# A change to a kernel

A Trainium2 kernel in raw Bass. Each change is traced through the code before it is run; then its result is given, and at the end why.

## The inputs

From the reference program:

~~~python
kernel_name = 'mk_adaln_ffn_d1_seqx_r2_b56b73'
~~~

The reference program's inputs, by name, type and shape:

~~~text
x: float32 [16, 512, 512]
fside_Bx1x1024x16_0: float32 [16, 1, 512, 16]
cond_1024: float32 [16, 512]
L0_cond_W: float32 [512, 512]
L0_cond_fc_bias: float32 [512]
L0_ffn_w_router: float32 [512, 16]
L0_ffn_b_router: float32 [16]
L0_ffn_w1: float32 [2048, 512]
L0_ffn_b1: float32 [2048]
L0_ffn_w2: float32 [512, 2048]
L0_ffn_b2: float32 [512]
~~~

## The kernel

This version passes the check below. Parts that the changes do not touch are left out, as marked.

~~~python
from contextlib import ExitStack
import concourse.bass as bass
from concourse import mybir
P = 128
NB = 16
NTOK = 512
D = 512
NE = 16
KC = D // P
TOPK = 4
ROWS = NB * NTOK
TILE = 512
FULL = (ROWS * TOPK - NE * (TILE - 1) + TILE - 1) // TILE
HALF = TILE // 2
HALVES = (ROWS * TOPK - FULL * TILE + NE * (HALF - 1)) // HALF
NTILE = FULL + (HALVES + 1) // 2
SLOTS = 4 * NB
# ... lines 18 to 24 stand in the diff
NSUM = ROWS // SUM
ZP = 6 * RANK
# ... lines 27 to 32 stand in the diff
AX = mybir.AxisListType
F32 = mybir.dt.float32
F32R = mybir.dt.float32r
BF16 = mybir.dt.bfloat16
I32 = mybir.dt.int32
LOWRANK_SCALE = 1.0 / (512 * 16)
HI, LO = 0, 1
def unlocked_by(j):
    return (j + 19) // 4 - 1 if j < FULL else NB
def chunks(j):
# ... lines 43 to 48 stand in the diff
        if 1 <= s <= SLOTS:
            batch[s - 1] = n
            n += 1
        if 0 <= s - LAG + 1 < NTILE:
            for c in range(chunks(s - LAG + 1)):
                tile[s - LAG + 1, c] = n
# ... lines 55 to 57 left out
def rows_in(j):
    return sum(16 * (experts(i) + 1) for i in range(j % 2, j + 1, 2))
def per_half(j):
    return sum(experts(i) for i in range(j + 1))
def adaln_ffn(nc, xT, xrow, fvT, fuT, cond, fc, wT, wrT, br, w1T, b1T, w2T, b2R, outT):
    with ExitStack() as ctx:
        def sb(name, shape, dt):
            return ctx.enter_context(nc.sbuf_tensor(name, shape, dt))
        def sem(name):
            return ctx.enter_context(nc.semaphore(name))
        xg = nc.dram_tensor("xg", (LREG * NE, W), F32, kind="Internal").ap()
        yt = nc.dram_tensor("yt", (ROWS * TOPK, D), F32, kind="Internal").ap()
        table = nc.dram_tensor("table", (P, 8), I32, kind="Internal").ap()
        gbd = nc.dram_tensor("gbd", (NB, D), F32, kind="Internal").ap()
        w1f = sb("w1f", [P, NE, D], F32)
        w2f = sb("w2f", [P, NE, D], F32)
        w1c = sb("w1c", [P, 2, D], F32R)
        w2c = sb("w2c", [P, 2, D], F32R)
        w2l = sb("w2l", [P, NE, D], F32R)
        xs = sb("xs", [P, 2, KC, 2, NTOK], F32R)
        stx = sb("stx", [P, 4, D], F32)
        grow = sb("grow", [P, 2, 4, W], F32)
        gsb = sb("gsb", [P, KC, 2, TILE], F32R)
        gr = sb("gr", [P, 2, 4, W], F32)
        ys = sb("ys", [P, 2, 4, D], F32)
        hv = sb("hv", [P, TILE], F32)
        hh = sb("hh", [P, TILE], F32R)
        hl = sb("hl", [P, TILE], F32R)
        fu = sb("fu", [ZB, D], F32)
# ... lines 87 to 90 left out
        base = sb("base", [P, NE], BF16)
        tokid = sb("tokid", [P, SLOTS], I32)
# ... lines 93 to 100 left out
        top = sb("top", [P, 4, 8], F32)
        rep = sb("rep", [P, 4, NE + 4], F32)
        keep = sb("keep", [P, 4, NE], BF16)
# ... lines 104 to 110 stand in the diff
        tpair = sb("tpair", [NE, 2], BF16)
        tpos = sb("tpos", [NE, 1], I32)
        tval = sb("tval", [NE, 2, 4], I32)
        thalf = sb("thalf", [NE, 2], I32)
        hoff = sb("hoff", [NE, 2], F32)
        tzero = sb("tzero", [P, 2, 4], I32)
        tabi = sb("tabi", [P, 2, 2, 4], I32)
        order = sb("order", [P, 2], I32)
        above = sb("above", [P, 4, TOPK - 1], F32)
# ... lines 120 to 122 left out
        ids = sb("ids", [P, 6, 4], I32)
        lay = [ctx.enter_context(nc.psum_tensor(f"lay{c}", [P, 512], F32)) for c in range(2)]
        trn = [ctx.enter_context(nc.psum_tensor(f"trn{c}", [P, 512], F32)) for c in range(2)]
        hid = ctx.enter_context(nc.psum_tensor("hid", [P, 512], F32))
        rps = ctx.enter_context(nc.psum_tensor("rps", [P, 512], F32))
        yps = [ctx.enter_context(nc.psum_tensor(f"yps{c}", [P, 512], F32)) for c in range(2)]
        lgs = rep[:, :, 0:NE]
        over, slot, stop8 = lexp, lsub, top
        wrf = ys[:, 1, 0, 0:KC * NE].rearrange("p (k e) -> p k e", k=KC)
        fcr = ys[0:NE, 0, 0, :]
        gb = ys[0:NE, 0, 1, :]
        wst = gr[:, 0, :, 0:D]
        spare, ebase, cnt, fold, fnew, isnew, tover, tdif, twice, tsec, tnum, tskip = (
# ... lines 136 to 139 left out
        uw = w2l[0:ZB, 12, :]
        zs = w2l[0:ZB, 13, :]
        vw = w2l[:, 14, 0:KC * 6 * RANK].rearrange("p (k a h r) -> p k a h r", k=KC, a=3, h=2)
# ... lines 143 to 149 stand in the diff
        xin = ([grow[:, n, 2 * m:2 * m + 2, 0:D] for n in range(2) for m in range(2)]
               + [w2f[:, 2 * m:2 * m + 2, :] for m in range(8)]
               + [w1f[:, 2 * m:2 * m + 2, :] for m in range(8)])
        early = 12
        gri = gr[:, :, :, :].bitcast(I32)
        s_w = [sem(f"s_w_{k}") for k in range(KC)]
# ... lines 156 to 163 stand in the diff
        s_last = [sem(f"s_last_{n}") for n in range(2)]
        s_gr = [sem(f"s_gr_{n}") for n in range(2)]
        g_z, g_id, g_up, g_tok, g_k = (sem(n) for n in ("g_z", "g_id", "g_up", "g_tok", "g_k"))
        p_z, p_w, p_r, p_lt, p_rk, p_cnt, p_pos, p_tn, p_f1, p_y = (
            sem(n) for n in ("p_z", "p_w", "p_r", "p_lt", "p_rk", "p_cnt", "p_pos", "p_tn", "p_f1", "p_y"))
        a_wh, a_xh, a_v, a_u, a_z, a_gel, a_exp, a_wr, a_tn, a_hv, a_hh, a_w1, a_w2, a_p2, a_one, a_y = (
            sem(n) for n in ("a_wh", "a_xh", "a_v", "a_u", "a_z", "a_gel", "a_exp", "a_wr", "a_tn", "a_hv", "a_hh",
                             "a_w1", "a_w2", "a_p2", "a_one", "a_y"))
        v_c, v_gb, v_wl, v_xl, v_v, v_u, v_z, v_wr, v_tn, v_id, v_lg, v_k, v_sub, v_keep, v_ms = (
            sem(n) for n in ("v_c", "v_gb", "v_wl", "v_xl", "v_v", "v_u", "v_z", "v_wr", "v_tn", "v_id", "v_lg",
                             "v_k", "v_sub", "v_keep", "v_ms"))
        v_sv, v_macc, v_ix, v_ta, v_tb, v_hl, v_w1, v_w2, v_p2, v_y, v_one, v_cnt, v_sum = (
            sem(n) for n in ("v_sv", "v_macc", "v_ix", "v_ta", "v_tb", "v_hl", "v_w1", "v_w2", "v_p2", "v_y", "v_one", "v_cnt", "v_sum"))
        block = ctx.enter_context(nc.Block())
        @block.sync
        def _(sp):
            def load_x(s):
                if s >= 4:
                    sp.wait_ge(v_xl, s - 3)
                sp.dma_start(stx[:, s % 4, :], xT[s]).then_inc(s_x[s % 4], 16)
# ... lines 184 to 187 left out
            def load_u(b):
# ... lines 189 to 193 left out
                sp.dma_start(fu[ZP:ZB, :], gbd[b:b + 1, :].broadcast_to([2, D])).then_inc(s_fu, 16)
# ... lines 195 to 204 left out
            sp.wait_ge(v_c, 1)
# ... lines 206 to 212 left out
            def load_tile(j):
                b = unlocked_by(j)
                if j >= FULL:
                    sp.wait_ge(s_tb, 16 * (NB + 2))
                    b = NB - 1
                else:
                    sp.wait_ge(s_tb, 16 * (b + 1))
                n, size = (experts(j), HALF) if j >= FULL else (1, TILE)
                at = []
# ... lines 222 to 230 stand in the diff
                    sp.wait_ge(v_wl, KC)
                else:
                    sp.wait_ge(p_tn, TURN_TILE[j - 2, 3] + 1)
                    sp.wait_ge(v_id, j - 1)
                    sp.wait_ge(v_w1, per_half(j - 2))
                for h in range(n):
                    sp.dma_start(gr[:, j % 2, size // P * h:size // P * (h + 1), :], xg[bass.DynSlice(at[h], size), :].rearrange(
# ... lines 238 to 240 left out
            def load_sum(i):
# ... lines 242 to 244 left out
                sp.dma_start(xin[i % n], xrow[i * SUM:(i + 1) * SUM, :].rearrange(
                    "(p h) d -> p h d", p=P)).then_inc(s_xr[i % n], 16)
            def load_parts(i):
                sp.dma_start(yin[i % len(yin)], yt[i * SUM * TOPK:(i + 1) * SUM * TOPK, :].rearrange(
                    "(p r) d -> p r d", p=P)).then_inc(s_yin[i % len(yin)], 16)
            for s in range(LAG + NTILE):
                b, q = divmod(s, 4)
                j = s - LAG
                if s + 8 < SLOTS:
                    load_x(s + 8)
                if q == 2 and b + 1 < NB:
                    load_u(b + 1)
                if q == 2 and b + 2 < NB:
                    load_v(b + 2)
                if 2 <= s < 2 + NE:
                    sp.dma_start(w1f[:, s - 2, :], w1T[s - 2]).then_inc(s_ws, 16)
# ... lines 261 to 268 stand in the diff
                if s == SLOTS + 16:
                    sp.wait_ge(p_tn, TURN_BATCH[SLOTS - 1] + 1)
                    sp.wait_ge(v_ix, NB)
                    sp.wait_ge(v_p2, NE)
                    sp.wait_ge(v_w2, PRE)
                if SLOTS + 16 <= s < SLOTS + 16 + early:
                    load_sum(s - SLOTS - 16)
            sp.wait_ge(v_w1, per_half(NTILE - 1))
            for i in range(early, len(xin)):
                load_sum(i)
# ... lines 279 to 286 stand in the diff
                                 "(p r) d -> p r d", p=P)[:, 4 * h:4 * h + 4, :]).then_inc(s_last[h], 16)
            for i in range(len(yin)):
                load_parts(i)
            for i in range(NSUM - 1):
# ... lines 291 to 293 left out
                elif i + len(yin) == NSUM - 1:
                    for h in range(2):
                        load_last(h)
                sp.dma_start(outT[i * SUM:(i + 1) * SUM, :].rearrange("(p h) d -> p h d", p=P),
                             ys[:, i // 2 % 2, i % 2 * 2:i % 2 * 2 + 2, :]).then_inc(s_out[i % 4], 16)
# ... lines 299 to 301 left out
            for h in range(2):
                sp.wait_ge(v_sum, 2 * i + 2 * h + 2)
                sp.dma_start(outT[i * SUM:(i + 1) * SUM, :].rearrange("(p h) d -> p h d", p=P)[:, h, :],
                             ys[:, i // 2 % 2, i % 2 * 2 + h, :]).then_inc(s_last[h], 16)
# ... lines 306 to 310 left out
        def _(pool):
            pool.memset(idf[:, :], 0.0).then_inc(g_z, 1)
            pool.memset(upper[:, :], 0.0).then_inc(g_z, 1)
            pool.memset(base[:, :], 0.0).then_inc(g_z, 1)
            pool.memset(tzero[:, :, 0:2], 0).then_inc(g_z, 1)
            pool.memset(tzero[:, :, 2:4], HALF).then_inc(g_z, 1)
            pool.wait_ge(g_z, 5)
            pool.affine_select(out=idf[:, :], in_=idf[:, :], compare_op=ALU.not_equal, fill=1.0, base=0,
# ... lines 319 to 332 stand in the diff
            pool.iota(twice[:, :], [[0, 1]], base=2 * 96, channel_multiplier=2,
                      allow_small_or_imprecise_dtypes=True).then_inc(g_k, 1)
            pool.iota(hoff[:, :], [[HALF, 2]], base=0, channel_multiplier=0,
                      allow_small_or_imprecise_dtypes=True).then_inc(g_k, 1)
            pool.iota(lim[:, :], [[LREG, NE]], base=LREG, channel_multiplier=0,
                      allow_small_or_imprecise_dtypes=True).then_inc(g_k, 1)
            pool.iota(order[:, :], [[1, 2]], base=0, channel_multiplier=2).then_inc(g_k, 1)
            def place_rows(b, q):
                pool.wait_ge(v_ix, b + 1)
                j = 4 * (b - RING + 3) - 1
                if j >= 0:
                    pool.wait_ge(s_gr[j % 2], 32 * (j // 2 + 1))
# ... lines 345 to 352 stand in the diff
                    pool.wait_ge(s_t0, 16)
                else:
                    pool.wait_ge(s_tb, 16 * n)
                if n < NB:
                    pool.indirect_dma_start(out=table, out_offset=bass.IndirectOffsetOnAxis(ap=tpos[:, 0:1], axis=0),
                                            in_=tval[:, :, :].rearrange("e h f -> e (h f)"),
                                            in_offset=None).then_inc(s_tb, 16)
                    return
                for h in range(2):
                    pool.indirect_dma_start(out=table.rearrange("r (h f) -> (r h) f", h=2),
                                            out_offset=bass.IndirectOffsetOnAxis(ap=thalf[:, h:h + 1], axis=0),
                                            in_=tval[:, h, :], in_offset=None).then_inc(s_tb, 16)
            def send(j, c):
                if c % 2 == 0:
                    pool.wait_ge(a_y, 2 * j + c // 2 + 1)
                else:
# ... lines 369 to 387 stand in the diff
            r = [act.alloc_register(f"r_act{n}") for n in range(6)]
            def split_w(k):
                act.wait_ge(s_w[k], 16)
                act.activation(wls[:, k, HI, :], wst[:, k, :], ACT.Copy).then_inc(a_wh, 1)
            def split_x(s):
# ... lines 393 to 396 left out
                act.activation(xs[:, b % 2, :, HI, q * P:(q + 1) * P],
                               stx[:, q, :].rearrange("p (k t) -> p k t", k=KC), ACT.Copy).then_inc(a_xh, 1)
            def split_v(b):
# ... lines 400 to 402 left out
                act.activation(vw[:, :, :, HI, :], fv[:, :, :].unsqueeze(2).broadcast_to([P, KC, 3, RANK]),
                               ACT.Copy).then_inc(a_v, 1)
            def split_u(b):
# ... lines 406 to 408 left out
                act.activation(uw[:, :], fu[:, :], ACT.Copy).then_inc(a_u, 1)
            def split_z(b):
                act.wait_ge(p_z, b + 1)
                if b > 0:
                    act.wait_ge(p_w, 4 * b)
# ... lines 414 to 423 stand in the diff
                if s >= 2:
                    act.wait_ge(p_r, s // 2)
                act.activation(gsa[:, :, HI, h * P:(h + 1) * P],
                               trn[n % 2][:, :].rearrange("p (k t) -> p k t", k=KC), ACT.Copy).then_inc(a_tn, 1)
            def take_tile(j, c):
# ... lines 429 to 432 left out
                act.activation(gsb[:, :, HI, c * P:(c + 1) * P],
                               trn[n % 2][:, :].rearrange("p (k t) -> p k t", k=KC), ACT.Copy).then_inc(a_tn, 1)
            def split_w1(j, h):
# ... lines 436 to 444 left out
                act.activation(w1x[h][:, HI, :], w1f[:, bass.DynSlice(e, 1), :].rearrange("p a d -> p (a d)"),
                               ACT.Copy).then_inc(a_w1, 1)
                return e
            def presplit_w2(e):
                act.wait_ge(p_w, SLOTS)
                act.activation(w2h[:, e, :], w2f[:, e, :], ACT.Copy).then_inc(a_p2, 1)
            def hidden(j, e):
# ... lines 452 to 454 left out
                n = TILE if j < FULL else HALF
                for h in range(len(e)):
                    act.activation(hv[:, h * n:(h + 1) * n], hid[:, h * n:(h + 1) * n], ACT.Relu,
                                   bias=b1c[:, bass.DynSlice(e[h], 1)]).then_inc(a_hv, 1)
            def split_hidden(j):
# ... lines 460 to 462 left out
                n = chunks(j) * P
                act.activation(hh[:, 0:n], hv[:, 0:n], ACT.Copy).then_inc(a_hh, 1)
            def split_w2(j, e):
                if j > 0:
                    act.wait_ge(p_y, 4 * j)
                act.activation(w2c[:, HI, :], w2f[:, bass.DynSlice(e, 1), :].rearrange("p a d -> p (a d)"),
                               ACT.Copy).then_inc(a_w2, 1)
# ... lines 470 to 478 stand in the diff
            for s in range(4):
                split_x(s)
# ... lines 481 to 484 left out
            act.activation(zs[ZP:ZB, :], hv[ZP:ZB, :], ACT.Copy).then_inc(a_one, 1)
            expert = {}
            for s in range(LAG + NTILE + 1):
                b, q = divmod(s, 4)
                j = s - LAG
                if q == 0 and b < NB:
                    split_z(b)
                if s + 4 < SLOTS:
                    split_x(s + 4)
                if q == 1 and b + 1 < NB:
# ... lines 495 to 497 left out
                if q == 2 and 1 <= b <= NB:
                    act.wait_ge(v_sub, b)
                    act.activation(lexp[:, :, :], lsub[:, :, :], ACT.Exp).then_inc(a_exp, 1)
                if s < SLOTS:
                    gelu(s)
                if s == 1:
                    act.wait_ge(s_br, 48)
                    act.activation(wrs[:, :, 0:NE], wrf, ACT.Copy).then_inc(a_wr, 1)
# ... lines 506 to 526 left out
        def _(dve):
            chain = [0]
            def step(ins):
                chain[0] += 1
                ins.then_inc(v_k, 1)
                dve.wait_ge(v_k, chain[0])
# ... lines 533 to 542 left out
            def split_x(s):
                b, q = divmod(s, 4)
                cols = slice(q * P, (q + 1) * P)
                dve.wait_ge(a_xh, s + 1)
                dve.tensor_tensor(xs[:, b % 2, :, LO, cols], stx[:, q, :].rearrange("p (k t) -> p k t", k=KC),
                                  xs[:, b % 2, :, HI, cols].bitcast(F32), ALU.subtract).then_inc(v_xl, 1)
# ... lines 549 to 560 left out
            def take_batch(s):
                n, h = TURN_BATCH[s], s % 2
                dve.wait_ge(a_tn, n + 1)
                dve.tensor_tensor(gsa[:, :, LO, h * P:(h + 1) * P],
                                  trn[n % 2][:, :].rearrange("p (k t) -> p k t", k=KC),
                                  gsa[:, :, HI, h * P:(h + 1) * P].bitcast(F32), ALU.subtract).then_inc(v_tn, 1)
            def take_tile(j, c):
                n = TURN_TILE[j, c]
                dve.wait_ge(a_tn, n + 1)
                dve.tensor_tensor(gsb[:, :, LO, c * P:(c + 1) * P],
                                  trn[n % 2][:, :].rearrange("p (k t) -> p k t", k=KC),
                                  gsb[:, :, HI, c * P:(c + 1) * P].bitcast(F32), ALU.subtract).then_inc(v_tn, 1)
# ... lines 573 to 579 stand in the diff
                                       last, ALU.is_gt))
                step(dve.tensor_reduce(kth[:, :], above[:, :, :], AX.X, ALU.add))
                if j < FULL:
                    dve.tensor_tensor(ids[:, j % 6, :], kth[:, :], gri[:, j % 2, :, D], ALU.add).then_inc(v_id, 1)
                    return
                chain[0] += 1
                dve.tensor_tensor(idd[:, :], kth[:, :], gri[:, j % 2, :, D], ALU.add).then_inc(v_k, 1)
# ... lines 587 to 589 left out
                dve.scalar_tensor_tensor(ids[:, j % 6, :], skip[:, :], float(TOPK * ROWS), idd[:, :],
                                         ALU.mult, ALU.max).then_inc(v_id, 1)
            def logits(b):
# ... lines 593 to 595 left out
                dve.tensor_scalar(lgT[:, :], rps[0:2 * NE, :], brc[:, 0:1], None, ALU.add).then_inc(v_lg, 1)
            def choose(b):
                halves = rps[:, 256:384].rearrange("p (q h e) -> p q e h", q=4, h=2)
                dve.wait_ge(p_lt, b + 1)
                step(dve.tensor_reduce(lgs, halves, AX.X, ALU.add))
# ... lines 601 to 603 left out
            def choose_rest(b):
                dve.wait_ge(a_exp, b + 1)
                step(dve.tensor_reduce(lsum[:, :], lexp[:, :, :], AX.X, ALU.add))
# ... lines 607 to 610 left out
                step(dve.memset(top[:, :, TOPK:8], -1.0))
# ... lines 612 to 616 left out
                dve.tensor_reduce(msum[:, :], keep[:, :, :].rearrange("p q e -> p e q"), AX.X,
                                  ALU.add).then_inc(v_ms, 1)
            def place(b):
# ... lines 620 to 624 left out
                dve.scalar_tensor_tensor(slot[:, :, :], over[:, :, :], -float(LRING), at,
                                         ALU.mult, ALU.add).then_inc(v_sv, 1)
                dve.wait_ge(v_sv, b + 1)
                step(dve.tensor_tensor(slot[:, :, :], slot[:, :, :], keep[:, :, :], ALU.mult))
                dve.wait_ge(v_ms, b + 1)
                dve.tensor_tensor(macc[:, :], macc[:, :], msum[:, :], ALU.add).then_inc(v_macc, 1)
# ... lines 631 to 642 stand in the diff
                dve.wait_ge(v_cnt, b + 1)
                step(dve.tensor_scalar(cmp[:, :], thr[:, :], cnt[:, 0:1], None, ALU.is_le))
                step(dve.tensor_reduce(fnew[:, :], cmp[:, :], AX.X, ALU.add))
                step(dve.tensor_tensor(isnew[:, :], fnew[:, :], fold[:, :], ALU.subtract))
                step(dve.tensor_copy(tpair[:, 0:1], fold[:, :]))
                dve.tensor_copy(tpair[:, 1:2], isnew[:, :]).then_inc(v_ta, 1)
            def partial_tiles():
                step(dve.scalar_tensor_tensor(cnt[:, :], fold[:, :], -float(TILE), cnt[:, :], ALU.mult, ALU.add))
                step(dve.tensor_scalar(isnew[:, :], cnt[:, :], 0.5, None, ALU.is_gt))
                step(dve.tensor_scalar(tsec[:, :], cnt[:, :], HALF + 0.5, None, ALU.is_gt))
                step(dve.tensor_tensor(tnum[:, :], isnew[:, :], tsec[:, :], ALU.add))
                step(dve.tensor_scalar(tpair[:, 0:1], fold[:, :], 2.0, None, ALU.mult))
                dve.tensor_copy(tpair[:, 1:2], tnum[:, :]).then_inc(v_ta, 1)
            def list_ends(n):
# ... lines 657 to 660 left out
                step(dve.tensor_scalar(tover[:, :], fold[:, :], RING - 0.5, -float(LRING), ALU.is_gt, ALU.mult))
                step(dve.scalar_tensor_tensor(tover[:, :], fold[:, :], float(TILE), tover[:, :], ALU.mult, ALU.add))
                step(dve.tensor_tensor(tover[:, :], tover[:, :], ebase[:, :], ALU.add))
            def tile_rows(n):
                dve.wait_ge(p_pos, n + 1)
                list_ends(n)
                step(dve.tensor_tensor(tdif[:, :], rps[0:NE, 452:453], spare[:, :], ALU.subtract))
                step(dve.scalar_tensor_tensor(tpos[:, :], tdif[:, :], isnew[:, 0:1], spare[:, :], ALU.mult, ALU.add))
                step(dve.tensor_tensor(tval[:, :, 1], tover[:, 0:1].broadcast_to([NE, 2]), hoff[:, :], ALU.add))
                step(dve.tensor_scalar(tval[:, :, 3], tover[:, 0:1].broadcast_to([NE, 2]), float(TILE - 1), None, ALU.add))
                dve.tensor_copy(fold[:, :], fnew[:, :]).then_inc(v_tb, 1)
                dve.wait_ge(v_tb, n + 1)
            def half_rows():
                dve.wait_ge(p_pos, NB + 1)
# ... lines 675 to 682 left out
                step(dve.tensor_tensor(tover[:, :], tover[:, :], cnt[:, :], ALU.add))
                step(dve.tensor_copy(tval[:, 0, 1:2], tskip[:, :]))
                step(dve.tensor_scalar(tval[:, 0, 3:4], tskip[:, :], float(HALF - 1), None, ALU.add))
                step(dve.tensor_scalar(tval[:, 1, 1:2], tover[:, :], -float(HALF), None, ALU.add))
                dve.tensor_scalar(tval[:, 1, 3:4], tover[:, :], -1.0, None, ALU.add).then_inc(v_tb, 1)
            def split_w1(j, h):
# ... lines 689 to 694 left out
                dve.tensor_tensor(w1x[h][:, LO, :], w1f[:, bass.DynSlice(e, 1), :].rearrange("p a d -> p (a d)"),
                                  w1x[h][:, HI, :].bitcast(F32), ALU.subtract).then_inc(v_w1, 1)
                return e
            def presplit_w2(e):
                dve.wait_ge(p_r, SLOTS // 2)
                dve.wait_ge(a_p2, e + 1)
                dve.tensor_tensor(w2l[:, e, :], w2f[:, e, :], w2h[:, e, :].bitcast(F32), ALU.subtract).then_inc(v_p2, 1)
            def split_w2(j, e):
                dve.wait_ge(a_w2, j + 1)
                dve.tensor_tensor(w2c[:, LO, :], w2f[:, bass.DynSlice(e, 1), :].rearrange("p a d -> p (a d)"),
                                  w2c[:, HI, :].bitcast(F32), ALU.subtract).then_inc(v_w2, 1)
            def hidden(j):
                dve.wait_ge(a_hh, j + 1)
                n = chunks(j) * P
# ... lines 709 to 717 stand in the diff
                chain[0] += 1
                dve.tensor_tensor(x, x, b2f[:, :].unsqueeze(1).broadcast_to([P, 2, D]), ALU.add).then_inc(v_k, 1)
            def total(i):
                x, y, two = xin[i % len(xin)], yin[i % len(yin)], gr[:, i % 2, :, 0:D]
                dve.wait_ge(s_yin[i % len(yin)], 16 * (i // len(yin) + 1))
                for h in range(2):
                    chain[0] += 1
                    dve.tensor_tensor(two[:, 2 * h:2 * h + 2, :], y[:, 4 * h:4 * h + 2, :], y[:, 4 * h + 2:4 * h + 4, :],
                                      ALU.add).then_inc(v_k, 1)
                dve.wait_ge(v_k, chain[0])
                dve.tensor_tensor(x, x, gr[:, i % 2, 0:4:2, 0:D], ALU.add).then_inc(v_sum, 1)
# ... lines 729 to 731 left out
                dve.tensor_tensor(ys[:, i // 2 % 2, i % 2 * 2:i % 2 * 2 + 2, :], x, gr[:, i % 2, 1:4:2, 0:D],
                                  ALU.add).then_inc(v_sum, 1)
            def total_last(h):
                i = NSUM - 1
                x, y, two = xin[i % len(xin)][:, h, :], yin[i % len(yin)], gr[:, i % 2, 2 * h:2 * h + 2, 0:D]
                dve.wait_ge(s_last[h], 16)
                step(dve.tensor_tensor(two, y[:, 4 * h:4 * h + 2, :], y[:, 4 * h + 2:4 * h + 4, :], ALU.add))
                dve.tensor_tensor(x, x, two[:, 0, :], ALU.add).then_inc(v_sum, 1)
# ... lines 740 to 742 left out
                dve.tensor_tensor(ys[:, i // 2 % 2, i % 2 * 2 + h, :], x, two[:, 1, :], ALU.add).then_inc(v_sum, 1)
            dve.memset(brc[:, :], 0.0).then_inc(v_c, 1)
            dve.memset(ones[:, :], 1.0).then_inc(v_c, 1)
# ... lines 746 to 751 stand in the diff
            dve.tensor_tensor(gb, gb, fcr, ALU.add).then_inc(v_gb, 1)
            split_v(0)
            for s in range(4):
# ... lines 755 to 759 left out
            for s in range(LAG + NTILE + 1):
                b, q = divmod(s, 4)
                j = s - LAG
                if q == 0 and b < NB:
                    split_z(b)
                if q == 2 and 1 <= b <= NB:
                    choose(b - 1)
                if s + 4 < SLOTS:
                    split_x(s + 4)
                if q == 1 and b + 1 < NB:
                    split_v(b + 1)
                if s == 1:
                    dve.wait_ge(s_br, 48)
                    dve.wait_ge(a_wr, 1)
                    dve.tensor_tensor(wrs[:, :, NE:2 * NE], wrf, wrs[:, :, 0:NE].bitcast(F32),
                                      ALU.subtract).then_inc(v_wr, 1)
                if 0 <= j - 1 < PRE:
                    split_w2(j - 1, expert[j - 1][0])
                if 0 <= j + 1 < NTILE:
# ... lines 779 to 791 stand in the diff
                if 1 <= s <= SLOTS:
                    take_batch(s - 1)
                if 0 <= j + 1 < NTILE:
                    expert[j + 1] = []
                for c in range(4):
                    if 0 <= j + 1 < NTILE and c < chunks(j + 1):
                        take_tile(j + 1, c)
                    if 0 <= j - 1 and c % 2 == 1 and c < chunks(j - 1):
                        result(j - 1, c)
                    if 0 <= j + 1 < NTILE and c - 2 + experts(j + 1) in (0, 1) and c < 2:
                        expert[j + 1].append(split_w1(j + 1, c - 2 + experts(j + 1)))
                if q == 3 and b + 1 < NB:
                    split_u(b + 1)
                if 0 <= j < NTILE:
                    hidden(j)
                if SLOTS + 2 <= s < SLOTS + 2 + NE // 2:
                    for e in range(2):
                        presplit_w2(2 * (s - SLOTS - 2) + e)
                if q == 2 and 1 <= b <= NB:
# ... lines 811 to 821 left out
        def _(pe):
            def lowrank_in(b):
# ... lines 824 to 829 left out
                pe.wait_ge(v_xl, 4 * (b + 1))
                for k in range(KC):
                    for h in (HI, LO):
                        last = pe.matmul(hid[0:ZP, :], vw[:, k, :, :, :].rearrange("p a h r -> p (a h r)"),
                                         xs[:, b % 2, k, h, :], start=(k == 0 and h == HI),
                                         stop=(k == KC - 1 and h == LO))
                last.then_inc(p_z, 1)
            def layer(s):
                b, q = divmod(s, 4)
                cols = slice(q * P, (q + 1) * P)
                if s >= 2:
                    pe.wait_ge(a_gel, s - 1)
                for k in range(KC):
                    if s == 0:
                        pe.wait_ge(v_wl, k + 1)
                    for a, h in ((HI, HI), (HI, LO), (LO, HI)):
                        pe.matmul(lay[s % 2][:, :], xs[:, b % 2, k, h, cols], wls[:, k, a, :],
# ... lines 847 to 850 left out
                pe.matmul(lay[s % 2][:, :], zs[:, cols], uw[:, :], start=False, stop=True).then_inc(p_w, 1)
            def turn_batch(s):
                b, q = divmod(s, 4)
                n = TURN_BATCH[s]
                pe.wait_ge(a_gel, s + 1)
# ... lines 856 to 862 stand in the diff
                b, half = divmod(s // 2, 2)
                pe.wait_ge(v_tn, TURN_BATCH[s] + 1)
                if s == 1:
                    pe.wait_ge(v_wr, 1)
# ... lines 867 to 870 left out
                for h in (HI, LO):
                    for k in range(KC):
                        last = pe.matmul(rps[0:2 * NE, half * 256:(half + 1) * 256], wrs[:, k, :], gsa[:, k, h, :],
                                         start=(h == HI and k == 0), stop=(h == LO and k == KC - 1))
                last.then_inc(p_r, 1)
            def turn_logits(b):
                pe.wait_ge(v_lg, b + 1)
                for q in range(4):
                    last = pe.transpose(rps[:, 256 + 2 * q * NE:256 + 2 * (q + 1) * NE], lgT[:, q * P:(q + 1) * P],
                                        idf[0:2 * NE, 0:2 * NE])
# ... lines 881 to 887 stand in the diff
                pe.matmul(o, upper[:, :], keep[:, :, :], start=True, stop=False)
                for q in range(3):
                    pe.matmul(o[:, q + 1:4, :], ones[:, :], keep[:, q:q + 1, :].broadcast_to([P, 3 - q, NE]),
                              start=False, stop=False)
                pe.matmul(o, ones[:, :], macc[:, :].unsqueeze(1).broadcast_to([P, 4, NE]), start=False, stop=False)
                pe.matmul(o, ones[:, :], base[:, :].unsqueeze(1).broadcast_to([P, 4, NE]), start=False, stop=False)
                pe.matmul(o, ones[0:1, :], ones[0:1, 0:4 * NE].rearrange("p (q e) -> p q e", q=4),
                          start=False, stop=True).then_inc(p_rk, 1)
            def counts(b):
                pe.wait_ge(v_macc, b + 1)
                pe.matmul(rps[0:NE, 450:451], macc[:, :], ones[:, 0:1], start=True, stop=True).then_inc(p_cnt, 1)
            def positions(n):
                pe.wait_ge(v_ta, n + 1)
                if n > 0:
                    pe.wait_ge(v_tb, n)
                pe.matmul(rps[0:NE, 452:453], ones[0:NE, 0:NE], tpair[:, 0:1], start=True, stop=False)
                pe.matmul(rps[0:NE, 452:453], upper[0:NE, 0:NE], tpair[:, 1:2], start=False,
                          stop=True).then_inc(p_pos, 1)
            r = [pe.alloc_register(f"r_pe{n}") for n in range(6)]
            expert = {}
            def turn_tile(j, c):
# ... lines 909 to 918 left out
                for k in range(KC):
                    last = pe.transpose(trn[n % 2][:, k * P:(k + 1) * P], gr[:, j % 2, c, k * P:(k + 1) * P],
                                        idf[:, :])
                last.then_inc(p_tn, 1)
            def ffn1(j):
                pe.wait_ge(v_w1, per_half(j))
                pe.wait_ge(a_tn, TURN_TILE[j, chunks(j) - 1] + 1)
                if j > 0:
                    pe.wait_ge(a_hv, per_half(j - 1))
                pe.wait_ge(v_z, min((j + LAG) // 4 + 1, NB))
# ... lines 929 to 935 left out
                pe.wait_ge(v_tn, TURN_TILE[j, chunks(j) - 1] + 1)
                for h, cols in enumerate(parts):
                    for k in range(KC):
                        last = pe.matmul(hid[:, cols], w1x[h][:, HI, k * P:(k + 1) * P], gsb[:, k, LO, cols],
                                         start=False, stop=(h == len(parts) - 1 and k == KC - 1))
                last.then_inc(p_f1, 1)
            def second(j, c):
# ... lines 943 to 945 left out
                return [w[:, bass.DynSlice(e, 1), :].rearrange("p a d -> p (a d)") for w in (w2h, w2l)]
            def ffn2(j, c):
# ... lines 948 to 954 left out
                if n >= 2:
                    pe.wait_ge(a_y if c % 2 == 0 else v_y, n // 2)
                w = second(j, c)
                for i, (hx, a) in enumerate(((hh, HI), (hh, LO), (hl, HI))):
                    last = pe.matmul(yps[c % 2][:, :], hx[:, c * P:(c + 1) * P], w[a],
                                     start=(i == 0), stop=(i == 2))
                last.then_inc(p_y, 1)
            pe.wait_ge(g_id, 1)
            pe.wait_ge(v_c, 5)
            for _ in range(WARM):
                pe.matmul(yps[1][:, 0:P], ones[:, :], ones[:, :], start=True, stop=True)
            for s in range(LAG + NTILE + 1):
                b, q = divmod(s, 4)
                j = s - LAG
                if s < SLOTS:
# ... lines 970 to 984 stand in the diff
                for c in range(4):
                    if 0 <= j + 1 < NTILE and c < chunks(j + 1):
# ... lines 987 to 992 stand in the diff
                    ranks(b - 1)
def kernel(**inputs):
# ... lines 995 to 999 left out
    def lay(v):
        return _np.ascontiguousarray(v)
    f = a["fside_Bx1x1024x16_0"][:, 0]
    arrays = {
        "xT": lay(a["x"].reshape(64, 128, 4, 128).transpose(0, 3, 2, 1).reshape(64, 128, 512)),
        "xrow": lay(a["x"].reshape(8192, 512)),
        "fvT": lay(f.reshape(16, 4, 128, 16).transpose(0, 2, 1, 3)),
        "fuT": lay(_np.broadcast_to(f.transpose(0, 2, 1)[:, None], (16, 6, 16, 512)).reshape(16, 96, 512)),
        "cond": lay(a["cond_1024"].reshape(16, 512)),
        "fc": lay(_np.broadcast_to(a["L0_cond_fc_bias"].reshape(1, 512), (16, 512))),
        "wT": lay(a["L0_cond_W"].transpose(1, 0).reshape(4, 128, 512)),
        "wrT": lay(a["L0_ffn_w_router"].reshape(4, 128, 16).transpose(1, 0, 2)),
        "br": lay(a["L0_ffn_b_router"].reshape(16, 1)),
        "w1T": lay(a["L0_ffn_w1"].reshape(16, 128, 4, 128).transpose(0, 3, 2, 1).reshape(16, 128, 512)),
        "b1T": lay(a["L0_ffn_b1"].reshape(16, 128).transpose(1, 0)),
        "w2T": lay(a["L0_ffn_w2"].transpose(1, 0).reshape(16, 128, 512)),
        "b2R": lay(_np.broadcast_to(a["L0_ffn_b2"].reshape(1, 512), (128, 512))),
    }
    nc = _bacc.Bacc("TRN2", target_bir_lowering=False, num_devices=1, dynamic_dma_scratch_size=2048)
    args = [nc.dram_tensor(n, v.shape, _mybir.dt.from_np(v.dtype), kind="ExternalInput").ap()
            for n, v in arrays.items()]
    args.append(nc.dram_tensor("outT", (8192, 512), _mybir.dt.float32, kind="ExternalOutput").ap())
# ... lines 1022 to 1024 left out
~~~

## The check

Each version is built for the chip and then run in the instruction-level simulator with its race detector on. The run must end, and the outputs must be finite and agree with the reference within bounds. A version can fail by a data race, a semaphore race, a deadlock, NaN or inf, wrong values, a read of memory that it has not written, or a refusal by the build. The simulator fills memory that was never written with NaN and refuses most reads of bytes that still belong to an earlier tile. The race detector takes semaphore waits and drains, with what follows from them, as order. Queue order serves between TensorE's matmuls and transposes, except in the row-tile case below; on another engine it does not order a compute instruction's write after an earlier compute instruction's read, whatever the distance. It also counts as data races, when nothing orders them, two engines on one PSUM bank and 32-partition quadrant, reads included; two matmuls from different row tiles of one tiling mode into one bank and quadrant; and two Pool instructions in which different Q7 cores both read or both write the same 16 partitions, the cores being counted from each operand's start partition. A wait on an engine's compute instruction covers its earlier compute instructions. Most reads of SBUF or PSUM bytes last written under another tensor's name are refused, padding included.

## Change 1, to the kernel above

~~~diff
--- before.py
+++ after.py
@@ -18,7 +18,7 @@
 LAG = 28
 RING = 12
 LRING = RING * TILE
-LREG = LRING + TILE
+LREG = LRING + TILE // 2
 W = D + 16
 RANK = 16
 SUM = 256
@@ -27,6 +27,7 @@
 ZB = ZP + 2
 WARM = 48
 PRE = 46
+LATE = 36
 AHEAD = 9
 ALU = mybir.AluOpType
 ACT = mybir.ActivationFunctionType
@@ -43,6 +44,18 @@
     return 2 if j == NTILE - 1 and HALVES % 2 == 1 else 4
 def experts(j):
     return 1 if j < FULL else chunks(j) // 2
+def row_buffer(b):
+    return b % 3 if b < 6 else b % 2
+def rows_sent(b):
+    return 64 * sum(row_buffer(i) == row_buffer(b) for i in range(b + 1))
+def rows_before(b):
+    return max((i for i in range(b) if row_buffer(i) == row_buffer(b)), default=None)
+def result_buffer(j):
+    return j % 2 if j < LATE else (j - LATE) % 3
+def results_sent(j):
+    return 16 * sum(chunks(i) for i in range(j + 1) if result_buffer(i) == result_buffer(j))
+def results_before(j):
+    return max((i for i in range(j) if result_buffer(i) == result_buffer(j)), default=None)
 def turn_counts():
     batch, tile, n = {}, {}, 0
     for s in range(LAG + NTILE):
@@ -104,7 +117,7 @@
         msum = sb("msum", [P, NE], F32)
         macc = sb("macc", [P, NE], BF16)
         lim = sb("lim", [P, NE], F32)
-        ix = sb("ix", [P, 2, 4, TOPK], I32)
+        ix = sb("ix", [P, 3, 4, TOPK], I32)
         thr = sb("thr", [NE, NE], F32)
         cmp = sb("cmp", [NE, NE], F32)
         small = sb("small", [NE, 12], F32)
@@ -143,7 +156,10 @@
         wrs = w2l[:, 14, KC * 6 * RANK:].rearrange("p (k e) -> p k e", k=KC)
         w2h = xs[:, :, :, :, :].rearrange("p n k h t -> p (n k h) t")
         w1x = (w1c, w2c)
-        growi = grow[:, :, :, :].bitcast(I32)
+        grows = [grow[:, n, :, :] for n in range(2)]
+        grows.append(ys[:, :, :, :].rearrange("p n c d -> p (n c d)")[:, 8 * D - 4 * W:].rearrange("p (q w) -> p q w", w=W))
+        growis = [g.bitcast(I32) for g in grows]
+        yss = (ys[:, 0, :, :], ys[:, 1, :, :], stx)
         b2f = hv
         yin = ([w2h[:, 8 * m:8 * m + 8, :].bitcast(F32) for m in range(2)]
                + [w2l[:, 8 * m:8 * m + 8, :].bitcast(F32) for m in range(2)])
@@ -156,8 +172,8 @@
         s_x = [sem(f"s_x_{n}") for n in range(4)]
         s_fv, s_fu, s_c, s_br, s_gb, s_ws, s_t0, s_tb, s_pad, s_b2 = (
             sem(n) for n in ("s_fv", "s_fu", "s_c", "s_br", "s_gb", "s_ws", "s_t0", "s_tb", "s_pad", "s_b2"))
-        s_sc = [[sem(f"s_sc_{n}_{q}") for q in range(4)] for n in range(2)]
-        s_y = [sem(f"s_y_{n}") for n in range(2)]
+        s_sc = [[sem(f"s_sc_{n}_{q}") for q in range(4)] for n in range(3)]
+        s_y = [sem(f"s_y_{n}") for n in range(3)]
         s_yin = [sem(f"s_yin_{n}") for n in range(len(yin))]
         s_xr = [sem(f"s_xr_{n}") for n in range(len(xin))]
         s_out = [sem(f"s_out_{n}") for n in range(4)]
@@ -222,9 +238,10 @@
                 for h in range(n):
                     sp.reg_load(r[2 * (j % 2) + h], table[j:j + 1, 4 * h + 1:4 * h + 2])
                     at.append(sp.snap(r[2 * (j % 2) + h], min_val=0, max_val=LREG * NE - size))
-                for q in range(4):
-                    sp.wait_ge(s_sc[b % 2][q], 64 * (b // 2 + 1))
-                    sp.wait_ge(s_sc[1 - b % 2][q], 64 * ((b - 1) // 2 + 1))
+                for i in range(b + 1):
+                    if i + 3 > b or i == 5:
+                        for q in range(4):
+                            sp.wait_ge(s_sc[row_buffer(i)][q], rows_sent(i))
                 if j >= FULL:
                     sp.wait_ge(s_pad, 16 * NE)
                 if j < 2:
@@ -261,8 +278,8 @@
                     sp.dma_start(w2f[:, s - 2, :], w2T[s - 2]).then_inc(s_ws, 16)
                 if LAG <= s < LAG + 3 * NE and (s - LAG) % 3 == 0:
                     e = (s - LAG) // 3
-                    sp.dma_start(xg[e * LREG:e * LREG + TILE, :],
-                                 xrow.rearrange("r d -> (r d)")[0:TILE * W].rearrange("(r d) -> r d", d=W)
+                    sp.dma_start(xg[e * LREG:e * LREG + HALF, :],
+                                 xrow.rearrange("r d -> (r d)")[0:HALF * W].rearrange("(r d) -> r d", d=W)
                                  ).then_inc(s_pad, 16)
                 if 0 <= j + 2 < NTILE:
                     load_tile(j + 2)
@@ -279,8 +296,8 @@
             sp.wait_ge(v_hl, NTILE)
             sp.dma_start(b2f[:, :], b2R).then_inc(s_b2, 16)
             sp.wait_ge(p_y, 4 * NTILE - 4 + chunks(NTILE - 1))
-            for n in range(2):
-                sp.wait_ge(s_y[n], 16 * sum(chunks(j) for j in range(n, NTILE, 2)))
+            for j in range(NTILE - 3, NTILE):
+                sp.wait_ge(s_y[result_buffer(j)], results_sent(j))
             def load_last(h):
                 sp.dma_start(yin[(NSUM - 1) % len(yin)][:, 4 * h:4 * h + 4, :],
                              yt[(NSUM - 1) * SUM * TOPK:NSUM * SUM * TOPK, :].rearrange(
@@ -319,14 +336,17 @@
                                pattern=[[-1, P]], channel_multiplier=1).then_inc(g_id, 1)
             pool.affine_select(out=upper[:, :], in_=upper[:, :], compare_op=ALU.is_ge, fill=1.0, base=0,
                                pattern=[[-1, P]], channel_multiplier=1).then_inc(g_up, 1)
-            pool.iota(base[0:1, :], [[LREG, NE]], base=TILE, channel_multiplier=0,
-                      allow_small_or_imprecise_dtypes=True).then_inc(g_up, 1)
+            for p, each, first in ((0, LRING, 0), (32, HALF, HALF)):
+                pool.wait_ge(g_up, 1 + p // 32)
+                pool.iota(base[p:p + 1, :], [[each, NE]], base=first, channel_multiplier=0,
+                          allow_small_or_imprecise_dtypes=True).then_inc(g_up, 1)
+            pool.wait_ge(g_up, 3)
             pool.iota(tokid[:, :], [[TOPK * P, SLOTS]], base=0, channel_multiplier=TOPK).then_inc(g_tok, 1)
             pool.iota(thr[:, :], [[TILE, NE]], base=TILE, channel_multiplier=0,
                       allow_small_or_imprecise_dtypes=True).then_inc(g_k, 1)
             pool.iota(spare[:, :], [[0, 1]], base=96, channel_multiplier=1,
                       allow_small_or_imprecise_dtypes=True).then_inc(g_k, 1)
-            pool.iota(ebase[:, :], [[0, 1]], base=TILE, channel_multiplier=LREG,
+            pool.iota(ebase[:, :], [[0, 1]], base=HALF, channel_multiplier=LREG,
                       allow_small_or_imprecise_dtypes=True).then_inc(g_k, 1)
             pool.iota(tval[:, :, 0], [[0, 2]], base=0, channel_multiplier=1).then_inc(g_k, 1)
             pool.memset(tval[:, :, 1:4], 0).then_inc(g_k, 1)
@@ -345,8 +365,8 @@
                     pool.wait_ge(s_gr[1 - j % 2], 32 * ((j - 1) // 2 + 1))
                 for k in range(TOPK):
                     pool.indirect_dma_start(
-                        out=xg, out_offset=bass.IndirectOffsetOnAxis(ap=ix[:, b % 2, q, k:k + 1], axis=0),
-                        in_=grow[:, b % 2, q, :], in_offset=None).then_inc(s_sc[b % 2][q], 16)
+                        out=xg, out_offset=bass.IndirectOffsetOnAxis(ap=ix[:, row_buffer(b), q, k:k + 1], axis=0),
+                        in_=grows[row_buffer(b)][:, q, :], in_offset=None).then_inc(s_sc[row_buffer(b)][q], 16)
             def place_tiles(n):
                 pool.wait_ge(v_tb, n + 1)
                 if n == 0:
@@ -369,19 +389,23 @@
                     pool.wait_ge(v_y, 2 * j + c // 2 + 1)
                 pool.indirect_dma_start(
                     out=yt, out_offset=bass.IndirectOffsetOnAxis(ap=ids[:, j % 6, c:c + 1], axis=0),
-                    in_=ys[:, j % 2, c, :], in_offset=None, bounds_check=ROWS * TOPK - 1,
-                    oob_is_err=False).then_inc(s_y[j % 2], 16)
+                    in_=yss[result_buffer(j)][:, c, :], in_offset=None, bounds_check=ROWS * TOPK - 1,
+                    oob_is_err=False).then_inc(s_y[result_buffer(j)], 16)
             for s in range(LAG + NTILE + 2):
                 b, q = divmod(s, 4)
                 j = s - LAG - 2
+                if SLOTS - 4 <= s - 7 < SLOTS:
+                    place_rows(NB - 1, (s - 7) % 4)
                 if 0 <= j < NTILE:
                     for c in range(chunks(j)):
                         send(j, c)
-                if 0 <= s - 7 < SLOTS:
+                if 0 <= s - 7 < SLOTS - 4:
                     place_rows((s - 7) // 4, (s - 7) % 4)
-                if q == 0 and 2 <= b <= NB + 1:
+                if q == 0 and 2 <= b <= NB:
                     place_tiles(b - 2)
-                if s == 4 * (NB + 1) + 3:
+                if s == 4 * (NB + 1) + 1:
+                    place_tiles(NB - 1)
+                if s == 4 * (NB + 1) + 4:
                     place_tiles(NB)
         @block.scalar
         def _(act):
@@ -414,10 +438,12 @@
                 act.activation(zs[0:ZP, :], hid[0:ZP, :], ACT.Copy, scale=LOWRANK_SCALE).then_inc(a_z, 1)
             def gelu(s):
                 b, q = divmod(s, 4)
-                if b >= 2:
-                    act.wait_ge(s_sc[b % 2][q], 64 * (b // 2))
+                if rows_before(b) is not None:
+                    act.wait_ge(s_sc[row_buffer(b)][q], rows_sent(rows_before(b)))
+                if s == 8:
+                    act.wait_ge(v_wr, 1)
                 act.wait_ge(p_w, s + 1)
-                act.activation(grow[:, b % 2, q, 0:D], lay[s % 2][:, :], ACT.Gelu).then_inc(a_gel, 1)
+                act.activation(grows[row_buffer(b)][:, q, 0:D], lay[s % 2][:, :], ACT.Gelu).then_inc(a_gel, 1)
             def take_batch(s):
                 n, h = TURN_BATCH[s], s % 2
                 act.wait_ge(p_tn, n + 1)
@@ -470,9 +496,14 @@
             def result(j, c):
                 n = 2 * j + c // 2
                 act.wait_ge(p_y, 4 * j + c + 1)
-                if j >= 2:
-                    act.wait_ge(s_y[j % 2], 64 * (j // 2))
-                act.activation(ys[:, j % 2, c, :], yps[c % 2][:, :], ACT.Copy).then_inc(a_y, 1)
+                if results_before(j) is not None:
+                    act.wait_ge(s_y[result_buffer(j)], results_sent(results_before(j)))
+                elif j >= LATE:
+                    act.wait_ge(v_xl, SLOTS)
+                if j == 1:
+                    for q in range(4):
+                        act.wait_ge(s_sc[2][q], rows_sent(5))
+                act.activation(yss[result_buffer(j)][:, c, :], yps[c % 2][:, :], ACT.Copy).then_inc(a_y, 1)
             for dst, src in ((gb, cond), (fcr, fc)):
                 act.dma_start(dst, src).then_inc(s_c, 16)
             split_v(0)
@@ -573,7 +604,7 @@
             def take_ids(j):
                 dve.wait_ge(s_gr[j % 2], rows_in(j))
                 if j >= 6:
-                    dve.wait_ge(s_y[j % 2], 64 * (j // 2 - 2))
+                    dve.wait_ge(s_y[result_buffer(j - 6)], results_sent(j - 6))
                 last = tabi[:, j % 2, :, 3:4].unsqueeze(2).broadcast_to([P, 2, 2, TOPK - 1])
                 step(dve.tensor_tensor(above[:, :, :].rearrange("p (h c) k -> p h c k", h=2),
                                        gri[:, j % 2, :, D + 1:D + 4].rearrange("p (h c) k -> p h c k", h=2),
@@ -631,12 +662,12 @@
                 four(lambda q: dve.max(stop8[:, q, :], slot[:, q, :]))
                 if b == 0:
                     dve.wait_ge(g_tok, 1)
-                if b >= 2:
+                if rows_before(b) is not None:
                     for q in range(4):
-                        dve.wait_ge(s_sc[b % 2][q], 64 * (b // 2))
-                step(dve.tensor_copy(growi[:, b % 2, :, D], tokid[:, 4 * b:4 * b + 4]))
-                step(dve.tensor_scalar(growi[:, b % 2, :, D + 1:D + 4], stop8[:, :, 0:TOPK - 1], -1.0, None, ALU.add))
-                dve.tensor_scalar(ix[:, b % 2, :, :], stop8[:, :, 0:TOPK], -1.0, None, ALU.add).then_inc(v_ix, 1)
+                        dve.wait_ge(s_sc[row_buffer(b)][q], rows_sent(rows_before(b)))
+                step(dve.tensor_copy(growis[row_buffer(b)][:, :, D], tokid[:, 4 * b:4 * b + 4]))
+                step(dve.tensor_scalar(growis[row_buffer(b)][:, :, D + 1:D + 4], stop8[:, :, 0:TOPK - 1], -1.0, None, ALU.add))
+                dve.tensor_scalar(ix[:, row_buffer(b), :, :], stop8[:, :, 0:TOPK], -1.0, None, ALU.add).then_inc(v_ix, 1)
             def full_tiles(b):
                 dve.wait_ge(p_cnt, b + 1)
                 dve.tensor_copy(cnt[:, :], rps[0:NE, 450:451]).then_inc(v_cnt, 1)
@@ -709,9 +740,14 @@
                 dve.tensor_tensor(hl[:, 0:n], hv[:, 0:n], hh[:, 0:n].bitcast(F32), ALU.subtract).then_inc(v_hl, 1)
             def result(j, c):
                 dve.wait_ge(p_y, 4 * j + c + 1)
-                if j >= 2:
-                    dve.wait_ge(s_y[j % 2], 64 * (j // 2))
-                dve.tensor_copy(ys[:, j % 2, c, :], yps[c % 2][:, :]).then_inc(v_y, 1)
+                if results_before(j) is not None:
+                    dve.wait_ge(s_y[result_buffer(j)], results_sent(results_before(j)))
+                elif j >= LATE:
+                    dve.wait_ge(a_xh, SLOTS)
+                if j == 1 or (j == 0 and c == 3):
+                    for q in range(4):
+                        dve.wait_ge(s_sc[2][q], rows_sent(5))
+                dve.tensor_copy(yss[result_buffer(j)][:, c, :], yps[c % 2][:, :]).then_inc(v_y, 1)
             def with_bias(i):
                 dve.wait_ge(s_xr[i % len(xin)], 16 * (i // len(xin) + 1))
                 x = xin[i % len(xin)]
@@ -746,6 +782,7 @@
             dve.memset(macc[:, :], 0.0).then_inc(v_c, 1)
             dve.memset(fold[:, :], 0.0).then_inc(v_c, 1)
             dve.memset(grow[:, :, :, D:W], 0.0).then_inc(v_c, 1)
+            dve.memset(grows[2][:, :, D:W], 0.0).then_inc(v_c, 1)
             dve.memset(hv[ZP:P, :], 1.0).then_inc(v_one, 1)
             step(dve.memset(prob[:, :, :], -1.0))
             dve.wait_ge(s_c, 32)
@@ -779,13 +816,17 @@
                     take_ids(j + 1)
                 if q == 2 and 1 <= b <= NB:
                     choose_rest(b - 1)
-                if q == 3 and 1 <= b <= NB:
+                if q == 3 and 1 <= b < NB:
                     full_tiles(b - 1)
-                if q == 0 and 2 <= b <= NB + 1:
+                if q == 0 and 2 <= b <= NB:
                     tile_rows(b - 2)
+                if s == 4 * (NB + 1):
+                    full_tiles(NB - 1)
                 if s == 4 * (NB + 1) + 1:
+                    tile_rows(NB - 1)
+                if s == 4 * (NB + 1) + 2:
                     partial_tiles()
-                if s == 4 * (NB + 1) + 2:
+                if s == 4 * (NB + 1) + 3:
                     half_rows()
                 if q == 1 and 1 <= b <= NB:
                     logits(b - 1)
@@ -856,7 +897,7 @@
                 if n >= 2:
                     pe.wait_ge(v_tn, n - 1)
                 for k in range(KC):
-                    last = pe.transpose(trn[n % 2][:, k * P:(k + 1) * P], grow[:, b % 2, q, k * P:(k + 1) * P],
+                    last = pe.transpose(trn[n % 2][:, k * P:(k + 1) * P], grows[row_buffer(b)][:, q, k * P:(k + 1) * P],
                                         idf[:, :])
                 last.then_inc(p_tn, 1)
             def router(s):
@@ -881,7 +922,7 @@
                 last.then_inc(p_lt, 1)
             def ranks(b):
                 pe.wait_ge(v_keep, b + 1)
-                pe.wait_ge(g_up, 2)
+                pe.wait_ge(g_up, 3)
                 if b > 0:
                     pe.wait_ge(v_macc, b)
                 o = rps[:, 384:384 + 4 * NE].rearrange("p (q e) -> p q e", q=4)
@@ -970,15 +1011,13 @@
                     if q == 0:
                         lowrank_in(b)
                     layer(s)
-                if q == 0 and 2 <= b <= NB + 1:
+                if q == 0 and 2 <= b <= NB:
                     positions(b - 2)
-                if s == 4 * (NB + 1) + 2:
-                    positions(NB)
                 if s % 2 == 1 and 3 <= s <= SLOTS + 1:
                     router(s - 2)
                 if 1 <= s <= SLOTS:
                     turn_batch(s - 1)
-                if q == 3 and 1 <= b <= NB:
+                if q == 3 and 1 <= b < NB:
                     counts(b - 1)
                 if 0 <= j < NTILE:
                     ffn1(j)
@@ -987,6 +1026,12 @@
                         turn_tile(j + 1, c)
                     if 0 <= j - 1 and c < chunks(j - 1):
                         ffn2(j - 1, c)
+                if s == 4 * NB + 3:
+                    counts(NB - 1)
+                if s == 4 * (NB + 1):
+                    positions(NB - 1)
+                if s == 4 * (NB + 1) + 2:
+                    positions(NB)
                 if q == 1 and 1 <= b <= NB:
                     turn_logits(b - 1)
                 if q == 2 and 1 <= b <= NB:
~~~

### Trace

1. Hunks in order.
- `LREG` becomes `LRING + TILE // 2` = 6144 + 256 = 6400. `LATE = 36` is new.
- New helpers: `row_buffer`, `rows_sent`, `rows_before`, `result_buffer`, `results_sent`, `results_before`.
- `ix` gets 3 slots. `grows[2]` is a view of the tail of `ys`. `yss` adds `stx` as a third result buffer.
- `s_sc` goes to 3x4 semaphores and `s_y` to 3.
- `load_tile` waits, the pad DMA (HALF rows) and the final `s_y` waits are rewritten.
- Pool: `base` is split over partitions 0 and 32, `ebase` moves, scatter sources and the send/place order change.
- ACT and DVE: `gelu`, `result`, `take_ids` and the index writes follow the new buffers; one memset is added.
- `full_tiles`, `tile_rows`, `partial_tiles`, `half_rows`, `counts`, `positions` and `place_tiles` move near the end.

2. Are the new bases exact in BF16? Partition 0 holds 6144e = 2048·3e, with 3e at most 45. Partition 32 holds 256(e+1), at most 16 multiples. Both fit eight significant bits, and the `ones` matmul over `base` adds them to 6400e + 256. That equals `ebase` = 256 + 6400e. The `g_up` count is 1 after the select, 2 and 3 after the two iotas; `pe.wait_ge(g_up, 3)` covers both. Exact.

3. Is a region still large enough? Ring rows run from 6400e + 256 to 6400e + 6399. The last full tile starts at 256 + 11·512 and ends at 6400. A half tile ending at its last row starts no lower than `ebase` - 256 = 6400e, which the HALF-row pad fills. Lines 675 to 682 are left out, but the printed `tval[:, 1, 1:2]` uses `-float(HALF)`. Nothing printed needs a pad of TILE rows.

4. Where does `grows[2]` lie? `ys` has 4096 words per partition; the view begins at 4096 - 4·528 = 1984. It covers `ys[:, 0, 3, 448:512]` and all of `ys[:, 1]`. `wrf` is words 2048 to 2111, inside q = 0. `gelu(8)` is the first writer there, since `row_buffer(2)` = 2, and it carries `if s == 8: act.wait_ge(v_wr, 1)`. The DVE step that posts `v_wr` waits on `a_wr`, so both reads of `wrf` precede. `fcr` and `gb` end at word 1024, clear of the view.

5. The added memset covers columns 512 to 527 of each row of the view, starting at words 2496, 3024, 3552 and 4080, none in `wrf`. It is the sixth `v_c` increment, after brc, ones, macc, fold and grow; PE's wait for 5 still names the first five. The scatter that reads those columns waits on `v_ix`, a later DVE instruction, so the memset is covered.

6. Row buffers by hand: b = 0..5 use 0,1,2,0,1,2; b = 6, 7, 8 use 0,1,0. Buffer 2 serves b = 2 and b = 5 only. Each `place_rows` posts four increments of 16 on one `s_sc[n][q]`, so `rows_sent(2)` = 64 and `rows_sent(5)` = 128. `rows_before(5)` = 2 and `rows_before(6)` = 3. Counts match.

7. Results next write `ys` over the view. `result(0, 3)` writes `ys[:, 0, 3, :]`, which overlaps words 1984 to 2047. The guard is `if j == 1 or (j == 0 and c == 3):` with `dve.wait_ge(s_sc[2][q], rows_sent(5))` for q = 0..3. So DVE waits until `s_sc[2][3]` is 128. No race, but can the wait be met?

8. Who brings `s_sc[2][3]` to 128? Its first 64 come from `place_rows(2, 3)`, the second 64 from `place_rows(5, 3)`. On Pool the call is `place_rows((s - 7) // 4, (s - 7) % 4)`, so b = 5, q = 3 means s - 7 = 23, s = 30. That is below SLOTS - 4 = 60, hence the call after the sends, not the new early one.

9. What does Pool issue earlier at s = 30? `j = s - LAG - 2` = 30 - 28 - 2 = 0, so `send(0, c)` runs for c = 0..3. For c = 3 it executes `pool.wait_ge(v_y, 2 * j + c // 2 + 1)`, which is `v_y >= 2`.

10. Who posts `v_y` = 2? DVE handles odd c: `result(0, 1)` posts 1 and `result(0, 3)` posts 2, at s = 29 of its loop. `result(0, 3)` stands behind the wait of step 7. The cycle is: DVE waits on `s_sc[2][3]` = 128, which needs Pool's `place_rows(5, 3)`; Pool stands before it at `v_y >= 2`, which needs DVE's `result(0, 3)`. Pool and DVE each run their own in-order stream, so neither can step past its wait.

11. Could another increment free either side? `s_sc[2]` is touched only by `place_rows` with `row_buffer(b)` = 2, and no third such b exists. `v_y` is posted only in DVE's `result`. Tile 0 is a full tile (FULL = 25103 // 512 = 49), so `chunks(0)` = 4 and c = 3 is always sent. The cycle does not depend on data or timing. Had the wait been for q = 0..2 alone, s = 27, 28 and 29 would have met it; q = 3 falls exactly one call too late.

12. Remaining places. `result(1, 0)` on ACT has the same guard, but sits a step later: Pool would reach `send(1, ...)` at s = 31, after `place_rows(5, 3)`, so that guard alone would close. The `stx` buffer first appears at j = 38 (s_tile step 66 and later), guarded by `v_xl` or `a_xh` at SLOTS; `results_before(36)` = 34 and `results_before(37)` = 35 keep the older counts. NTILE = 49 + 23 = 72, and the final three `s_y` waits name three different buffers.

13. The late reorder: tile 45 is the first needing `tile_rows(15)`, now at s = 69, with `place_tiles(15)` on Pool at s = 69, before DVE's `take_ids(45)` at s = 72. `positions(15)` on PE comes at s = 68 after `counts(15)` at 67. No second cycle is evident.

14. Weighing: addresses, bases and buffer overlaps close. The Pool/DVE cycle at the first tile's fourth result is certain on every schedule and comes before any output is written. The forecast is a hang, with DVE at `s_sc[2][3] >= 128` and Pool at `v_y >= 2`.

Verdict before the run: it deadlocks (chance of passing: 3 in 100).

### Result

The version deadlocked.

~~~text
DeadlockException: Deadlock detected!
simulate(): machine quiescent with 12 timeline(s) still parked — deadlock:
  Core 0: DVE waits for PL, PL waits for DVE.
  Core 0: DVE is stuck at I-9862 (TensorCopy, kernel.py:750): s_sc_2_3 (Sem129) is 64 and must be >= 128. PL I-3081 (DMACopy, kernel.py:367) would add 16, but comes 3 instructions after I-3076, where PL is stuck; 3 more instructions would add to it.
  Core 0: PL is stuck at I-3076 (RegisterMove, just before kernel.py:390): v_y (Sem220) is 1 and must be >= 2. DVE I-9862 (TensorCopy, kernel.py:750) would add 1, but DVE is stuck at it; 141 more instructions would add to it.
  Core 0: PE is stuck at I-15495 (EventSemaphore, just before kernel.py:1000): v_hl (Sem216) is 1 and must be >= 2. DVE I-9864 (TensorTensor, kernel.py:740) would add 1, but comes 1 instruction after I-9862, where DVE is stuck; 70 more instructions would add to it.
  Cor
~~~

## Trying a fix

Steps 7 to 11 found this cycle: DVE I-9862 has `s_sc_2_3` 64 of 128, PL I-3076 has `v_y` 1 of 2. `result(0, 3)` writes words 1536 to 2047; `grows[2]` meets them only in row q = 0, words 1984 to 2511. A repair must wait for that row alone; tile 1 keeps all four.

~~~diff
--- before.py
+++ after.py
@@ -746,5 +746,5 @@
                     dve.wait_ge(a_xh, SLOTS)
                 if j == 1 or (j == 0 and c == 3):
-                    for q in range(4):
+                    for q in range(4 if j == 1 else 1):
                         dve.wait_ge(s_sc[2][q], rows_sent(5))
                 dve.tensor_copy(yss[result_buffer(j)][:, c, :], yps[c % 2][:, :]).then_inc(v_y, 1)
~~~

`place_rows(5, 0)` stands at Pool step 27, before `send(0, 3)` at step 30, so the narrowed wait can be met. `v_y` then reaches 2, Pool passes to `place_rows(5, 3)`, and the four waits of tile 1 are met as well. Rows 1 to 3 start at word 2512, clear of the write. The main risk is a second fault in the reordered tail or the `stx` results, which the first run never reached; the printed counts there agree. Chance of passing: 77 in 100.

The patched version passed the check.

The run confirms that the narrowed wait ends the deadlock and that row q = 0 gives enough order before `result(0, 3)`; the patched version was not run on a chip. The patch cures the fault and gives up no part of the change. The try's sentence that a repair must wait for that row alone was too strict: order needs row q = 0, but by step 11 a wait for q = 0..2 could be met too. Tile 1 keeps all four waits, and no run tested whether each is needed. The tail and the `stx` results passed within the whole version, not alone.

## Why change 1 failed

The rule comes from the code: each stream passes its waits in order, so a wait must not need an increment that stands, directly or through other engines, behind a wait on the guarded instruction or on one after it in the same stream. The send-before-place order was harmless before, because `result` waited on no `s_sc` semaphore and the row buffers lay apart from `ys`. The debugging page of the Trainium skill lists unsatisfiable semaphore waits as a cause of hangs, so a chip would hang too (not run).

The trace in hindsight. Steps 7 to 11 decided it and hold. Step 11 also came near the repair: it asked what a wait for q = 0..2 alone would do, and by step 4's start of the view row q = 0 alone meets the write. Recounted: FULL = 49, NTILE = 72, first tile needing `tile_rows(15)` is 45; all hold. Step 3 leaned partly on left-out lines for the half-tile addresses. The patched version keeps the bases, the overlaps and the late reorder of steps 2 to 6, 12 and 13, so those doubts are settled for the simulator only. The trace named no second fault.

To carry over. When a buffer is overlaid on another and a new wait guards the reuse, make the wait cover every part that the write meets; a wait for more parts adds no needed order and is safe only if it can be met. Find the call that posts the last awaited increment, and check that its engine does not stand earlier at a wait that needs the guarded instruction or a later one of its stream, directly or through another engine, for the last index of the loop too.
